# A change to a kernel

A Trainium2 kernel in raw Bass. Each change is traced through the code before it is run; then its result is given, and at the end why.

## The inputs

From the reference program:

~~~python
kernel_name = 'mk_xattn_ffn_d4_seqx_r8_3d54bd'
~~~

The reference program's inputs, by name, type and shape:

~~~text
x: float32 [4, 256, 128]
ctx_1024: float32 [4, 512, 128]
mask_BxS2_bf0: bool [4, 512]
L0_xattn_Wq: float32 [128, 1024]
L0_xattn_bq: float32 [1024]
L0_xattn_Wk: float32 [128, 1024]
L0_xattn_bk: float32 [1024]
L0_xattn_Wv: float32 [128, 1024]
L0_xattn_bv: float32 [1024]
L0_xattn_Wo: float32 [1024, 128]
L0_xattn_bo: float32 [128]
L0_ffn_W_r: float32 [128, 128]
L0_ffn_W_k: float32 [128, 128]
L0_ffn_W_v: float32 [128, 128]
L0_ffn_mu_r: float32 [128]
L0_ffn_mu_k: float32 [128]
L1_xattn_w_query: float32 [128, 16, 64]
L1_xattn_b_query: float32 [16, 1, 64]
L1_xattn_w_value: float32 [128, 16, 64]
L1_xattn_b_value: float32 [16, 1, 64]
L1_xattn_w_key: float32 [128, 16, 64]
L1_xattn_b_key: float32 [16, 1, 64]
L1_xattn_w_projection: float32 [16, 128, 64]
L1_xattn_b_projection: float32 [1, 128]
L1_ffn_g_info: float32 [12, 2, 128]
L1_ffn_W_qkv: float32 [128, 384]
L1_ffn_W_proj: float32 [128, 128]
L1_ffn_b_proj: float32 [128]
L2_ffn_enc_W: float32 [128, 256]
L2_ffn_enc_b: float32 [256]
L2_ffn_s2c_W: float32 [256, 64]
L2_ffn_s2c_b: float32 [64]
L2_ffn_rW1: float32 [64, 64]
L2_ffn_rb1: float32 [64]
L2_ffn_rW2: float32 [64, 8]
L2_ffn_rb2: float32 [8]
L2_ffn_We1: float32 [8, 64, 128]
L2_ffn_be1: float32 [8, 128]
L2_ffn_We2: float32 [8, 128, 64]
L2_ffn_be2: float32 [8, 64]
L2_ffn_c2s_W: float32 [64, 256]
L2_ffn_c2s_b: float32 [256]
L2_ffn_dec_W: float32 [256, 128]
L2_ffn_dec_b: float32 [128]
L2_ffn_ln_g: float32 [128]
L2_ffn_ln_b: float32 [128]
L3_xattn_Wq: float32 [128, 128]
L3_xattn_bq: float32 [128]
L3_xattn_Wk: float32 [128, 128]
L3_xattn_bk: float32 [128]
L3_xattn_Wv: float32 [128, 128]
L3_xattn_bv: float32 [128]
L3_xattn_Wo: float32 [128, 128]
L3_xattn_bo: float32 [128]
L3_ffn_Wg: float32 [128, 8]
L3_ffn_bg: float32 [8]
L3_ffn_W1: float32 [8, 128, 128]
L3_ffn_b1: float32 [8, 128]
L3_ffn_W2: float32 [8, 128, 128]
L3_ffn_b2: float32 [8, 128]
~~~

## The kernel

This version passes the check below. Parts that the changes do not touch are left out, as marked.

~~~python
from contextlib import ExitStack
import concourse.bass as bass
from concourse import mybir
F32 = mybir.dt.float32
BF16 = mybir.dt.bfloat16
U8 = mybir.dt.uint8
U32 = mybir.dt.uint32
ALU = mybir.AluOpType
ACT = mybir.ActivationFunctionType
AX = mybir.AxisListType
ds = bass.ds
P = 128
D = 128
B, L, S2 = 4, 256, 512
# ... lines 15 to 17 left out
HALFBANK, BANK = 256, 512
# ... lines 19 to 27 left out
C_OWN = 407
C_DIAG = 471
C_SUM = 983
C_ONE = 988
C_SEL = 1116
C_LAST = 1120
# ... lines 34 to 44 stand in the diff
class Kit:
    def __init__(self, nc, stack):
        self.nc, self.stack = nc, stack
        self.local = None
        self.stage_done = self.sem("stage_done")
    def sb(self, name, shape, dt=F32):
        return self.stack.enter_context(self.nc.sbuf_tensor(name, shape, dt))
    def lb(self, name, shape, dt=F32):
        return self.local.enter_context(self.nc.sbuf_tensor(name, shape, dt))
# ... lines 54 to 58 left out
class LayerNorm:
# ... lines 60 to 85 left out
    def vector_norm(self, v, n, src, dst):
        v.wait_ge(self.s_rstd, n + 1)
        v.wait_ge(self.s_mv, TILES * (n + 1))
        for t in range(TILES):
            v.tensor_scalar(dst[:, t, :], src[:, t, :], self.mv[:, t, 0:1], self.rstd[:, t:t + 1],
                            ALU.subtract, ALU.mult).then_inc(self.s_y, 1)
    def tensor_transpose(self, pe, n, m):
        for t in range(TILES):
            pe.wait_ge(self.s_y, TILES * n + t + 1)
            mm = pe.transpose(self.k.PS[:, self.TPS[t // 4], (t % 4) * P:(t % 4) * P + P], self.k.y[:, t, :], self.k.ident)
            if t % 4 == 3:
                mm.then_inc(self.s_tps, 1)
    def scalar_yT(self, act, m):
        for h in range(2):
            act.wait_ge(self.s_tps, 2 * m + h + 1)
            act.copy(self.k.yT[:, h * BANK:h * BANK + BANK], self.k.PS[:, self.TPS[h], :]).then_inc(self.s_yT, 1)
# ... lines 102 to 124 left out
class WideAttention:
    PAIRS, R, HD = B * 8, 8, 64
    S = ((0, 1), (2, 3))
    T, G = (4, 5), (6, 7)
# ... lines 129 to 162 left out
    def keys(self, qt):
# ... lines 164 to 169 left out
    def load_vo(self, sp, wv, bv, bo, wo):
        sp.dma_start(self.wv[:, :], wv).then_inc(self.wvo_in, 16)
        sp.dma_start(self.bv[:, :], bv.unsqueeze(0).to_broadcast((P, 8 * P))).then_inc(self.wvo_in, 16)
        sp.dma_start(self.bo[:, :], bo.unsqueeze(0).to_broadcast((P, P))).then_inc(self.wvo_in, 16)
# ... lines 174 to 177 left out
    def tensor(self, pe):
        k, w, PS, ident = self.k, self.w, self.k.PS, self.k.ident
# ... lines 180 to 265 left out
    def vector(self, v):
        k, w, PS = self.k, self.w, self.k.PS
# ... lines 268 to 272 left out
        def take_v(n):
            r = n % 8
            v.wait_ge(self.w.v_ps, self.n0 + n + 1)
            v.tensor_tensor(w.v[:, n % 2, 0:n_kt, :], PS[:, self.bank(("v", n)), 0:n_kt * P].rearrange("p (t d) -> p t d", t=n_kt),
                            self.bv[:, r * P:r * P + P].unsqueeze(1).to_broadcast((P, n_kt, P)), ALU.add).then_inc(self.w.v_sb, 1)
# ... lines 278 to 289 left out
        def repeat(n):
            v.wait_ge(self.w.iv_few, self.n0 + n + 1)
            v.tensor_copy(w.inv[:, n % 2, :, :].rearrange("p t (h f) -> p t h f", h=2),
                          w.inv_few[:, :, :].unsqueeze(3).to_broadcast((P, QT, 2, 64))).then_inc(self.w.iv, 1)
# ... lines 294 to 335 left out
    def scalar(self, act):
        w, PS = self.w, self.k.PS
        def take_k(n):
            act.wait_ge(self.w.k_ps, self.n0 + n + 1)
            act.activation(w.kT[:, n % 2, 0:self.most], PS[:, self.bank(("k", n)), 0:self.most], ACT.Identity,
                           bias=self.bk[:, n % 8:n % 8 + 1]).then_inc(self.w.k_sb, 1)
        def exponent(n, qt):
            act.wait_ge(self.w.mx, 2 * (self.n0 + n) + qt + 1)
            for h in range(2):
                act.activation(w.probs[:, qt, h, 0:self.keys(qt)], PS[:, self.S[qt][h], 0:self.keys(qt)], ACT.Exp,
                               bias=w.nmax[:, (2 * n + qt) % 4, h:h + 1], accum_out=w.sums[:, n % 2, qt, h:h + 1]).then_inc(self.w.ex, 1)
# ... lines 347 to 351 left out
        def take_spread(n):
            act.wait_ge(self.w.sp_ps, self.n0 + n + 1)
            act.copy(w.spread[:, n % 2, :], PS[:, self.bank(("t", n)), 0:L]).then_inc(self.w.sp_sb, 1)
# ... lines 355 to 371 left out
class ShiftMix:
# ... lines 373 to 390 left out
    def load(self, sp, wr, wk, wv, mu_r, mu_k):
        for i, w in enumerate((wr, wk, wv)):
            sp.dma_start(self.w_in[:, i, :], w).then_inc(self.loaded, 16)
        for i, m in enumerate((mu_r, mu_k)):
            sp.dma_start(self.mu[:, i:i + 1], m.unsqueeze(1)).then_inc(self.loaded, 16)
    def tensor(self, pe):
        PS = self.k.PS
# ... lines 398 to 420 left out
        PS = self.k.PS
# ... lines 422 to 445 left out
    def scalar(self, act):
        PS = self.k.PS
        for f in range(2):
            act.wait_ge(self.k_ps, f + 1)
            act.activation(self.kr[:, f * BANK:f * BANK + BANK], PS[:, 1 + f, :], ACT.Relu).then_inc(self.kr_sb, 1)
# ... lines 451 to 453 left out
class NarrowAttention:
    S, O, G = (0, 1, 2, 3), (4, 5), (6, 7)
# ... lines 456 to 461 left out
        self.keys = L if by_class else S2
# ... lines 463 to 473 left out
            self.mask = k.sb(n + "mask", [1, B * S2 // 4], U32)
# ... lines 475 to 617 left out
    def vector_find(self, v):
        cst = self.k.cst
# ... lines 620 to 644 left out
        v.tensor_tensor(dots, dots, self.ss[:, TILES * HEADS8:].unsqueeze(1).to_broadcast((P, TILES, HEADS8)), ALU.mult).then_inc(self.own, 1)
# ... lines 646 to 649 left out
        v.scalar_tensor_tensor(self.ends[:, 1, :], reg, -BIG, self.sim[:, :], ALU.mult, ALU.subtract).then_inc(self.own, 1)
# ... lines 651 to 655 left out
        v.tensor_scalar(self.ends_2[:, :], cst[0:2, C_ID:C_ID + 2], self.ends_1[:, 0:1], None, ALU.mult).then_inc(self.own, 1)
# ... lines 657 to 669 left out
        v.tensor_tensor(c[:, :, 3], reg, c[:, :, 0], ALU.subtract).then_inc(self.own, 1)
# ... lines 671 to 675 left out
        for dst, bank in ((self.cq, 2), (self.ck, 4)):
# ... lines 677 to 681 left out
    def vector(self, v):
        PS, cst, x = self.k.PS, self.k.cst, self.k.x
        v.wait_ge(self.loaded, self.n_loads)
        v.tensor_tensor(x[:, :, :], x[:, :, :], self.bo[:, :].unsqueeze(1).to_broadcast((P, TILES, P)), ALU.add).then_inc(self.x_add, 1)
# ... lines 686 to 724 left out
        def halve(b):
            v.wait_ge(self.nm, 2 * b + 2)
            v.wait_ge(self.rm_sb, b + 1)
            first = self.attT[:, :, 0:REG]
            v.scalar_tensor_tensor(first, first, 0.5, self.rout[:, b % 2, :, :], ALU.mult, ALU.add).then_inc(self.half, 1)
# ... lines 730 to 745 left out
        def register_normalise(b):
# ... lines 747 to 750 left out
            v.scalar_tensor_tensor(self.ratt[0:self.QR, :], PS[0:self.QR, self.bank(("rp", 0, b)), :], self.rinv[0:self.QR, 0:1],
                                   cst[0:self.QR, C_DIAG:C_DIAG + 4 * P], ALU.mult, ALU.mult).then_inc(self.rp_sb, 1)
# ... lines 753 to 798 left out
    def scalar(self, act):
        PS = self.k.PS
        def take_k(i, b):
# ... lines 802 to 805 left out
            if self.by_class:
                act.copy(self.kp[:, b % 3, 2 * i:2 * i + 2, :], bank.rearrange("p (t l) -> p t l", t=2)).then_inc(self.k_sb, 1)
            else:
                act.activation(self.kp[:, b % 3, i, :], bank, ACT.Identity, bias=self.bkp[:, i:i + 1]).then_inc(self.k_sb, 1)
        def take_v(i, b):
            act.wait_ge(self.v_ps, 2 * b + i + 1)
            act.copy(self.v[:, b % 2, i * BANK:i * BANK + BANK], PS[:, self.bank(("v", i, b)), :]).then_inc(self.v_sb, 1)
# ... lines 813 to 817 left out
        def take_o(i, b):
# ... lines 819 to 821 left out
            act.copy(self.o[:, i, :], PS[:, self.O[i], :]).then_inc(self.o_sb, 1)
        def repeat(b):
            act.wait_ge(self.iv_few, b + 1)
            act.copy(self.inv[:, :, :], self.inv_few[:, :].unsqueeze(2).to_broadcast((P, QT * HEADS8, 32))).then_inc(self.iv, 1)
# ... lines 826 to 831 left out
        def register_turned(b):
            act.wait_ge(self.rt_ps, b + 1)
            act.copy(self.rpT[:, :], PS[:, self.bank(("rt", 0, b)), 0:2 * self.QR]).then_inc(self.rt_sb, 1)
# ... lines 835 to 872 left out
    def tensor_find(self, pe):
        PS = self.k.PS
# ... lines 875 to 880 left out
        pe.transpose(PS[0:2, 2, 0:P], self.ends_p[:, :], self.k.ident).then_inc(self.reduced, 1)
        pe.wait_ge(self.own, 16)
        pe.matmul(PS[:, 3, 0:2], self.k.cst[0:2, C_ONE:C_ONE + P], self.ends_2[:, :], start=True, stop=True).then_inc(self.reduced, 1)
        pe.wait_ge(self.own, 25)
        for side, bank in ((0, 2), (2, 4)):
# ... lines 886 to 888 left out
    def tensor(self, pe):
        k, PS, cst, ident = self.k, self.k.PS, self.k.cst, self.k.ident
# ... lines 891 to 909 left out
        def keys(i, b):
# ... lines 911 to 1040 left out
        for b in range(-1, B):
# ... lines 1042 to 1065 left out
            if self.by_class:
                if now:
                    turned_scores(1, b)
                if far:
                    keys(0, b + 2)
                    keys(1, b + 2)
# ... lines 1072 to 1100 left out
            else:
                if far:
                    keys(2, b + 2)
                    keys(3, b + 2)
# ... lines 1105 to 1115 left out
        inverse_spread(0, B - 1)
        inverse_spread(1, B - 1)
        output(B - 1)
class Warping:
    LANES, E, H, HAND = 16, 32, 128, 2
    SLOTS = H + HAND * (LANES - 1)
# ... lines 1122 to 1128 stand in the diff
        self.k = k
        E, SLOTS, LANES, ROW = self.E, self.SLOTS, self.LANES, self.ROW
        self.aa = k.aa
# ... lines 1132 to 1144 stand in the diff
        self.fin = k.lb("w_crossing", [P, 4, ROW])
        self.least = k.lb("w_least", [P, 2])
        self.least_T = k.lb("w_least_turned", [P, 2, E])
# ... lines 1148 to 1169 stand in the diff
        for slot in range(SLOTS):
            for kind in ("min", "halo", "scan", "An"):
                if (kind == "halo" and not 1 <= slot <= SLOTS - self.HAND) or (kind == "An" and not slot):
                    continue
                n += 1
                self.after[kind, slot - (kind == "An")] = n
        self.after["An", SLOTS - 1] = n + 1
        n = 0
        for slot in reversed(range(SLOTS)):
            for kind in ("gate", "carry", "found"):
                if kind == "carry" and not self.HAND - 1 <= slot <= SLOTS - 2:
                    continue
                n += 1
                self.after[kind, slot] = n
    def scalar_aa(self, act):
        for p in range(self.LANES):
            act.activation(self.k.PS[:, 5, 0:D], self.k.ctxP[:, p, :], ACT.Square, accum_out=self.aa[:, p:p + 1]).then_inc(self.aa_sb, 1)
            act.wait_ge(self.aa_sb, p + 1)
    def pool_ones(self, pool):
# ... lines 1189 to 1195 stand in the diff
        PS, k, E, H = self.k.PS, self.k, self.E, self.H
        pe.wait_ge(k.ln.s_yT, self.yT_in)
        for h in range(8):
            if h == 1:
                pe.wait_ge(self.sq_done, 1)
                pe.wait_ge(self.filled, 4)
                for b in range(B):
                    mm = pe.matmul(PS[32 * b:32 * b + 32, 7, 0:L], self.ones[:, :], self.sq[:, b * L:b * L + L], start=True, stop=True)
# ... lines 1204 to 1206 left out
            for i in range(4):
                p = 4 * (h % 4) + i
                for b in range(B):
                    if h < 4:
                        rows, cols = k.ctxT[:, b, E * p:E * p + E], k.yT[:, b * L:b * L + H]
                    else:
# ... lines 1213 to 1229 stand in the diff
    def scalar_distances(self, act):
        act.wait_ge(self.k.ln.s_yT, self.yT_in)
        act.activation(self.sq[:, :], self.k.yT[:, :], ACT.Square).then_inc(self.sq_done, 1)
        act.wait_ge(self.filled, 4)
        for h in range(8):
            act.wait_ge(self.dist_done, 4 * h + 4)
# ... lines 1236 to 1295 stand in the diff
        v.memset(self.R[:, 1:1 + self.HAND, 0], self.FAR).then_inc(self.ready, 1)
        v.memset(self.Mn[:, :, self.E], self.FAR).then_inc(self.ready, 1)
        v.tensor_copy(self.Dz[:, :, self.E], k.cst[:, C_SENT:C_SENT + 1].to_broadcast((P, self.SLOTS))).then_inc(self.ready, 1)
        v.memset(self.step[:, 0:self.E], 1.0).then_inc(self.ready, 1)
        v.tensor_copy(self.step[:, self.E:], k.cst[:, C_STOP:C_STOP + 1]).then_inc(self.ready, 1)
        v.stream_shuffle(self.ctxR[:, :, :], k.ctxP[:, ::-1, :], mask=list(range(31, -1, -1))).then_inc(self.ready, 1)
        v.wait_ge(self.aa_sb, LANES)
        v.stream_shuffle(self.aa[:, LANES:2 * LANES], self.aa[:, 0:LANES][:, ::-1], mask=list(range(31, -1, -1))).then_inc(self.ready, 1)
        v.wait_ge(self.ready, 8)
        v.tensor_copy(self.R[:, 0, 0:1], k.cst[:, C_HALO:C_HALO + 1]).then_inc(self.ready, 1)
        v.wait_ge(self.bb_ps, 1)
        v.tensor_copy(self.bb[:, :], PS[:, 7, 0:L]).then_inc(self.ready, 1)
        v.wait_ge(self.ready, 10)
        for h in range(8):
# ... lines 1310 to 1312 left out
            bb = self.bb[:, 0:self.H] if h < 4 else self.bb[:, self.H:L]
            d2 = self.d2[:, h % 2, :].rearrange("p (i j) -> p i j", i=4)
            v.scalar_tensor_tensor(d2 if h < 4 else d2[:, :, ::-1], PS[:, h % 4, :].rearrange("p (i j) -> p i j", i=4), -2.0, bb.unsqueeze(1).to_broadcast((P, 4, self.H)),
                                   ALU.mult, ALU.add).then_inc(self.d2_done, 1)
            v.wait_ge(self.d2_done, h + 1)
            for i in range(4):
                v.tensor_scalar(d2[:, i, :], d2[:, i, :], self.aa[:, 4 * h + i:4 * h + i + 1], 0.0, ALU.add, ALU.max).then_inc(self.dist_done, 1)
    def vector_forward(self, v):
        E, HAND, SLOTS, R, Dz, Mn, after = self.E, self.HAND, self.SLOTS, self.R, self.Dz, self.Mn, self.after
# ... lines 1322 to 1325 left out
        cuts = (0, 16, 64, 112, SLOTS)
        for a, b in zip(cuts, cuts[1:]):
            v.transpose(Dz[:, a:b, 0:E], self.DL[:, a:b, :].rearrange("p s l -> p (s l)")).then_inc(self.ready, 1)
        v.wait_ge(self.ready, 14)
        def up_or_diagonal(s):
            v.tensor_tensor(self.An[:, s, :], R[:, s, 0:E], R[:, s + 1, 0:E], ALU.min).then_inc(self.fwd, 1)
        for s in range(SLOTS):
            if s:
                v.wait_ge(self.fwd, after["scan", s - 1])
            v.tensor_tensor(Mn[:, s % 2, 0:E], R[:, s, 0:E], R[:, s, upto], ALU.min).then_inc(self.fwd, 1)
            if 1 <= s <= SLOTS - HAND:
                v.stream_shuffle(R[:, s + HAND, 0:1], R[:, s, E + 1:], mask=above).then_inc(self.fwd, 1)
            v.wait_ge(self.fwd, after["min", s])
            v.tensor_tensor_scan(R[:, s + 1, 1:], Mn[:, s % 2, :], Dz[:, s, :], R[:, s + 1, 0:1], ALU.min, ALU.add).then_inc(self.fwd, 1)
            if s:
                up_or_diagonal(s - 1)
        v.wait_ge(self.fwd, after["scan", SLOTS - 1])
        up_or_diagonal(SLOTS - 1)
    def vector_cross(self, v):
        E, SLOTS, H, R, G, cst, n = self.E, self.SLOTS, self.H, self.R, self.G, self.k.cst, self.SLOTS - self.H + 1
        side, gap, total, at = (self.fin[:, i, 1:E + 1] for i in range(4))
        v.memset(G[:, :, E + 1], 0.0).then_inc(self.cross, 1)
        v.memset(self.gated[:, :, 0], 0.0).then_inc(self.cross, 1)
        v.tensor_tensor(self.ends[:, :, :], R[:, H:, 0:E + 1].rearrange("p s e -> p e s"),
                        cst[:, C_LAST:C_LAST + n].unsqueeze(1).to_broadcast((P, E + 1, n)), ALU.add).then_inc(self.cross, 1)
        v.wait_ge(self.cross, 3)
        v.tensor_reduce(self.fin[:, 2, 0:E + 1], self.ends[:, :, :], AX.X, ALU.min).then_inc(self.cross, 1)
        v.wait_ge(self.cross, 4)
        last, before = self.fin[:, 2, 1:E + 1], self.fin[:, 2, 0:E]
        v.tensor_tensor(side, last, before, ALU.min).then_inc(self.cross, 1)
        v.tensor_tensor(at, before, last, ALU.is_gt).then_inc(self.cross, 1)
        v.stream_shuffle(gap, last[:, ::-1], mask=list(range(31, -1, -1))).then_inc(self.cross, 1)
        v.wait_ge(self.cross, 7)
        v.scalar_tensor_tensor(total, side, cst[:, C_OTHER:C_OTHER + 1], gap, ALU.add, ALU.add).then_inc(self.cross, 1)
        v.tensor_tensor(at, at, cst[:, C_ROW:C_ROW + E], ALU.add).then_inc(self.cross, 1)
        v.wait_ge(self.cross, 8)
        v.tensor_reduce(self.least[:, 0:1], total, AX.X, ALU.min).then_inc(self.cross, 1)
        v.wait_ge(self.cross, 10)
        v.scalar_tensor_tensor(side, total, self.least[:, 0:1], at, ALU.is_equal, ALU.mult).then_inc(self.cross, 1)
        v.wait_ge(self.cross, 11)
        v.tensor_reduce(self.least[:, 1:2], side, AX.X, ALU.max).then_inc(self.cross, 1)
        v.wait_ge(self.cross, 12)
        for i in range(2):
            v.transpose(self.least_T[:, i, :], self.least[:, i:i + 1].to_broadcast((P, E))).then_inc(self.cross, 1)
        v.wait_ge(self.cross, 13)
        v.tensor_reduce(self.best[:, 0:1], self.least_T[:, 0, :], AX.X, ALU.min).then_inc(self.cross, 1)
        v.wait_ge(self.cross, 15)
        v.scalar_tensor_tensor(total, self.least_T[:, 0, :], self.best[:, 0:1], self.least_T[:, 1, :], ALU.is_equal, ALU.mult).then_inc(self.cross, 1)
        v.wait_ge(self.cross, 16)
        v.tensor_reduce(self.best[:, 1:2], total, AX.X, ALU.max).then_inc(self.cross, 1)
        v.wait_ge(self.cross, 17)
        v.tensor_scalar(side, cst[:, C_ROW:C_ROW + E], self.best[:, 1:2], cst[:, C_FLIP:C_FLIP + 1], ALU.is_lt, ALU.not_equal).then_inc(self.cross, 1)
        v.wait_ge(self.cross, 18)
        v.tensor_scalar(G[:, SLOTS, 1:E + 1], side, 2 * self.EXIT, None, ALU.mult).then_inc(self.cross, 1)
        v.wait_ge(self.cross, 19)
# ... lines 1381 to 1388 stand in the diff
            v.scalar_tensor_tensor(gated[:, s % 2, 1:], G[:, s + 1, 1:E + 1], self.EXIT + 0.5, self.key[:, s, :], ALU.is_gt, ALU.mult).then_inc(self.back, 1)
            if HAND - 1 <= s <= SLOTS - 2:
                v.stream_shuffle(G[:, s + 1 - HAND, E + 1:], G[:, s + 1, 0:1], mask=below).then_inc(self.back, 1)
            v.wait_ge(self.back, after["gate", s])
            v.tensor_tensor_scan(G[:, s, 0:E + 1][:, ::-1], self.step[:, :], gated[:, s % 2, :][:, ::-1], G[:, s, E + 1:], ALU.add, ALU.max).then_inc(self.back, 1)
# ... lines 1394 to 1406 stand in the diff
        self.norm = norm
        self.k = k
        NE, M, H = self.NE, self.M, self.H
        self.enc_w, self.enc_b = k.sb("moe_enc_w", [P, H]), k.sb("moe_enc_b", [P, 2])
        self.s2c_w, self.s2c_b = k.sb("moe_s2c_w", [P, 2, M]), k.sb("moe_s2c_b", [M, 1])
        self.r1_w, self.r1_b = k.sb("moe_router1_w", [M, 64]), k.sb("moe_router1_b", [64, 1])
# ... lines 1413 to 1415 left out
        self.c2s_w, self.c2s_b = k.sb("moe_c2s_w", [M, H]), k.sb("moe_c2s_b", [P, 2])
        self.dec_w, self.dec_b = k.sb("moe_dec_w", [P, 2, D]), k.sb("moe_dec_b", [1, D])
        self.ln_g, self.ln_b = k.sb("moe_ln_g", [P, D]), k.sb("moe_ln_b", [P, D])
# ... lines 1419 to 1450 left out
    def load(self, q, enc_W, enc_b, s2c_W, s2c_b, rW1, rb1, rW2, rb2, We1, be1, We2, be2, c2s_W, c2s_b, dec_W, dec_b, ln_g, ln_b):
        halves = lambda b: b.rearrange("(c p) -> p c", p=P)
        pairs = [(self.enc_w[:, :], enc_W), (self.enc_b[:, :], halves(enc_b)), (self.s2c_w[:, :, :], s2c_W.rearrange("(c p) m -> p c m", p=P)),
                 (self.s2c_b[:, :], s2c_b.unsqueeze(1)), (self.r1_w[:, :], rW1), (self.r1_b[:, :], rb1.unsqueeze(1)), (self.r2_w[:, :], rW2),
                 (self.r2_b[:, :], rb2.unsqueeze(0).to_broadcast((P, self.NE))), (self.e1_w[:, :, :], We1.rearrange("e m h -> m e h")),
# ... lines 1456 to 1464 left out
    def tensor(self, pe):
        PS, k, NE, M = self.k.PS, self.k, self.NE, self.M
# ... lines 1467 to 1477 left out
        for f in range(2):
            pe.wait_ge(self.by_v, f + 1)
            pe.matmul(PS[0:64, 6 + f, :], self.r1_w[:, :], self.contT[:, f * BANK:f * BANK + BANK], start=True, stop=True).then_inc(self.product, 1)
# ... lines 1481 to 1484 left out
        for i in range(16):
# ... lines 1486 to 1491 left out
            pe.matmul(PS[:, 1 + i % 4, :], self.e1_w[:, e, :], self.contT[:, f * BANK:f * BANK + BANK], start=True, stop=True).then_inc(self.product, 1)
# ... lines 1493 to 1528 left out
    V_OFT = V_E2 + 2 * TILES + 2
    def scalar(self, act):
        PS, k = self.k.PS, self.k
        halves = lambda f: slice(f * BANK, f * BANK + BANK)
        act.wait_ge(self.loaded, self.n_loads)
        for f in range(2):
            for c in range(2):
                act.wait_ge(self.product, 2 * f + c + 1)
                act.activation(self.encT[:, c, halves(f)], PS[:, 2 * f + c, :], ACT.Sigmoid, bias=self.enc_b[:, c:c + 1]).then_inc(self.by_a, 1)
        for f in range(2):
            act.wait_ge(self.product, self.P_R1 + f + 1)
            act.activation(self.tanhT[:, halves(f)], PS[0:64, 6 + f, :], ACT.Tanh, bias=self.r1_b[:, 0:1]).then_inc(self.by_a, 1)
        act.wait_ge(self.by_v, 5)
        act.activation(self.p[:, :, :], self.p[:, :, :], ACT.Exp).then_inc(self.by_a, 1)
        for i in range(0, 16, 2):
            act.wait_ge(self.product, self.P_E1 + i + 1)
            act.activation(self.hT[:, i // 2, halves(0)], PS[:, 1 + i % 4, :], ACT.Relu, bias=self.e1_b[:, i // 2:i // 2 + 1]).then_inc(self.by_a, 1)
        act.wait_ge(self.product, self.P_GT + 1)
        act.copy(self.gT[:, :].rearrange("p (f c) -> p f c", f=2), PS[0:self.NE, 6:8, :]).then_inc(self.by_a, 1)
        for f in range(2):
            for c in range(2):
                act.wait_ge(self.product, self.P_C2S + 2 * f + c + 1)
                act.activation(self.spT[:, c, halves(f)], PS[:, (3, 4, 5, 6)[2 * f + c], :], ACT.Sigmoid, bias=self.c2s_b[:, c:c + 1]).then_inc(self.by_a, 1)
# ... lines 1552 to 1554 left out
    def vector(self, v):
        PS, NE, M = self.k.PS, self.NE, self.M
# ... lines 1557 to 1622 left out
    def vector_add(self, v):
        k = self.k
        tiles = lambda a: a[:, :].unsqueeze(1).to_broadcast((P, TILES, D))
        first = self.V_OFT + 2
        v.wait_ge(k.ln.s_y, TILES * (self.norm + 2))
        v.tensor_tensor(k.y[:, :, :], k.y[:, :, :], tiles(self.ln_g), ALU.mult).then_inc(self.by_v, 1)
        v.wait_ge(self.by_v, first + 1)
        v.tensor_tensor(k.y[:, :, :], k.y[:, :, :], tiles(self.ln_b), ALU.add).then_inc(self.by_v, 1)
        v.wait_ge(self.by_v, first + 2)
        v.tensor_tensor(k.x[:, :, :], k.x[:, :, :], k.y[:, :, :], ALU.add)
class TopOneMoE:
    NE = 8
    def __init__(self, k, norm):
        self.yT_in = 2 * (norm + 1)
        self.k = k
        NE = self.NE
# ... lines 1639 to 1672 left out
        PS, k, NE = self.k.PS, self.k, self.NE
# ... lines 1674 to 1708 left out
    def scalar(self, act):
        PS = self.k.PS
# ... lines 1711 to 1713 left out
        for i in range(self.STEPS):
            act.wait_ge(self.product, self.p_hidden(i))
            act.activation(self.h[:, i % 8, (i // 8) * BANK:(i // 8) * BANK + BANK], PS[:, (3, 6)[i % 2], :], ACT.Gelu,
                           bias=self.b1[:, i % 8:i % 8 + 1]).then_inc(self.by_a, 1)
    def vector(self, v):
        PS, NE = self.k.PS, self.NE
# ... lines 1720 to 1766 left out
def build(nc, a, cst_d, out):
    with ExitStack() as stack:
        k = Kit(nc, stack)
        k.PS = stack.enter_context(nc.psum_tensor("PS", [P, 8, BANK], F32))
        k.cst = k.sb("constants", [P, C_END])
        k.ident = k.cst[:, C_ID:C_ID + P]
# ... lines 1773 to 1776 left out
        k.ctxP = k.sb("ctx_by_lane", [P, S2 // 32, D])
        k.aa = k.sb("context_squares", [P, S2 // 16])
        k.identb = k.sb("ident_bf16", [P, P], BF16)
# ... lines 1780 to 1804 left out
        with ExitStack() as k.local:
            l2x = Warping(k, 4)
# ... lines 1807 to 1818 left out
        def _(sp):
            sp.dma_start(k.x[:, :, :], a["x"].rearrange("b (t p) d -> p (b t) d", p=P)).then_inc(x_in, 16)
            sp.dma_start(k.cst[:, :], cst_d).then_inc(cst_in, 16)
# ... lines 1822 to 1827 left out
            bias = lambda n: a["L1_xattn_" + n].rearrange("n o h -> (n o h)")
            l1x.load_qk(sp, wide("w_query"), wide("w_key"), bias("b_query"), bias("b_key"))
            l1x.load_vo(sp, wide("w_value"), bias("b_value"), a["L1_xattn_b_projection"].rearrange("o d -> (o d)"), a["L1_xattn_w_projection"])
            for b in range(B):
                sp.dma_start(k.ctxP[32 * b:32 * b + 32, :, :], ctx[b].rearrange("(p e) d -> e p d", e=32)).then_inc(ctxP_in, 16)
            qkv = a["L1_ffn_W_qkv"]
            l1f.load(sp, qkv[:, 0:D], qkv[:, D:2 * D], qkv[:, 2 * D:3 * D], a["L1_ffn_W_proj"], a["L1_ffn_b_proj"], g=a["L1_ffn_g_info"][0, 0])
# ... lines 1835 to 1842 left out
        def _(pool):
# ... lines 1844 to 1848 left out
            pool.tensor_copy(k.identb[:, :], k.ident).then_inc(cast_done, 1)
            pool.tensor_copy(k.trib[:, :], k.cst[:, C_TRI:C_TRI + P]).then_inc(cast_done, 1)
            pool.tensor_copy(k.classb[:, :], k.cst[0:3, C_CLASS:C_CLASS + P + REG]).then_inc(cast_done, 1)
# ... lines 1852 to 1855 left out
            k.meet(pool, 1)
            ln.pool_rstd(pool, 2)
            l1f.pool_pad(pool)
            k.meet(pool, 2)
            ln.pool_rstd(pool, 3)
            l1f.pool_rows(pool)
# ... lines 1862 to 1870 stand in the diff
            l3x.pool_pad(pool)
            l3x.pool_rows(pool)
            ln.pool_rstd(pool, 6)
            k.meet(pool, 5)
            ln.pool_rstd(pool, 7)
            k.meet(pool, 6)
# ... lines 1877 to 1879 left out
        def _(pe):
# ... lines 1881 to 1883 left out
            for t in range(B * S2 // P):
                mm = pe.transpose(k.PS[:, t // 4, (t % 4) * P:(t % 4) * P + P], ctx_nat[:, t, :], k.ident)
# ... lines 1886 to 1895 left out
            ln.tensor_transpose(pe, 2, 2)
            l1x.tensor(pe)
            k.meet(pe, 2)
            ln.tensor_transpose(pe, 3, 3)
            l1f.tensor_find(pe)
            l1f.tensor(pe)
# ... lines 1902 to 1907 stand in the diff
            l2f.tensor(pe)
            k.meet(pe, 5)
            ln.tensor_transpose(pe, 7, 6)
            l3x.tensor(pe)
            k.meet(pe, 6)
            ln.tensor_transpose(pe, 8, 7)
# ... lines 1914 to 1916 left out
        def _(act):
# ... lines 1918 to 1920 left out
            for b in range(B):
                act.wait_ge(ctx_turned, b + 1)
                act.copy(k.ctxT[:, b, :], k.PS[:, b, :]).then_inc(ctx_sb, 1)
# ... lines 1924 to 1936 left out
            l2x.scalar_aa(act)
            l1f.scalar_find(act)
            act.activation(warm[:, :], prime, ACT.Exp)
            l1f.scalar(act)
            k.meet(act, 3)
            l2x.scalar_fill(act)
# ... lines 1943 to 1950 stand in the diff
            l2f.scalar(act)
            k.meet(act, 5)
            ln.scalar_yT(act, 6)
            act.activation(warm[:, :], prime, ACT.Exp)
            l3x.scalar(act)
            k.meet(act, 6)
# ... lines 1957 to 1960 left out
        def _(v):
# ... lines 1962 to 1982 left out
            l2x.vector_distances(v)
            l2x.vector_forward(v)
            l2x.vector_cross(v)
            l2x.vector_backward(v)
            l2x.vector_expand(v)
# ... lines 1988 to 2000 left out
            k.meet(v, 7)
def constants():
    import numpy as np
    c = np.zeros((P, C_END), dtype=np.float32)
    p = np.arange(P)
    c[:, C_ID:C_ID + P] = np.eye(P)
# ... lines 2007 to 2013 stand in the diff
    c[:, C_OTHER] = np.where(p % 32 >= 16, Warping.FAR, 0.0)
    for lane in range(32):
        row, mine = 32 * (lane % 16) + np.arange(32), p % 32 == lane
        c[mine, C_LAST:C_LAST + 31] = np.where(np.arange(31) == 2 * (lane % 16), 0.0, Warping.FAR)
        c[mine, C_HOLD:C_HOLD + 30] = np.where(np.arange(30) >= 2 * (lane % 16), 2 * Warping.EXIT, 0.0)
        c[mine, C_ROW:C_ROW + 32] = 2 * row + 0.5 if lane < 16 else 2 * (511 - row) + 2
# ... lines 2020 to 2035 left out
def kernel(**inputs):
# ... lines 2037 to 2048 left out
    cst = nc.dram_tensor("constants_dram", arrays["constants_dram"].shape, F32, kind="ExternalInput").ap()
    out = nc.dram_tensor("out_dram", (B, L, D), F32, kind="ExternalOutput").ap()
    build(nc, args, cst, out)
    r = run_bass_kernel_spmd(nc, [arrays], core_ids=[0])
    return r.results[0]["out_dram"]
~~~

## The check

Each version is built for the chip and then run in the instruction-level simulator with its race detector on. The run must end, and the outputs must be finite and agree with the reference within bounds. A version can fail by a data race, a semaphore race, a deadlock, NaN or inf, wrong values, a read of memory that it has not written, or a refusal by the build. The simulator fills memory that was never written with NaN and refuses most reads of bytes that still belong to an earlier tile. The race detector takes semaphore waits and drains, with what follows from them, as order. Queue order serves between TensorE's matmuls and transposes, except in the row-tile case below; on another engine it does not order a compute instruction's write after an earlier compute instruction's read, whatever the distance. It also counts as data races, when nothing orders them, two engines on one PSUM bank and 32-partition quadrant, reads included; two matmuls from different row tiles of one tiling mode into one bank and quadrant; and two Pool instructions in which different Q7 cores both read or both write the same 16 partitions, the cores being counted from each operand's start partition. A wait on an engine's compute instruction covers its earlier compute instructions. Most reads of SBUF or PSUM bytes last written under another tensor's name are refused, padding included.

## Change 1, to the kernel above

~~~diff
--- before.py
+++ after.py
@@ -34,11 +34,11 @@
 C_HOLD = 1151
 C_ROW = 1181
 C_EXIT = 1213
-C_SENT = 1217
-C_STOP = 1218
-C_OTHER = 1219
-C_ROUND = 1220
-C_END = 1348
+C_SENT = 1218
+C_STOP = 1219
+C_OTHER = 1220
+C_ROUND = 1221
+C_END = 1349
 REG = 5
 HEADS8, D8 = 16, 8
 SCALE8 = float(D8) ** -0.5
@@ -1122,7 +1122,6 @@
     ROW = E + 2
     FAR, STEEP, EXIT = 1e18, 2.0 ** 60, 1000.0
     KEY_CUTS = tuple(range(0, 145, 16)) + (152, SLOTS)
-    HOLDS = 3
     CELL_CUTS = (0, 8) + tuple(range(16, 145, 16)) + (SLOTS,)
     def __init__(self, k, norm):
         self.yT_in = 2 * (norm + 1)
@@ -1132,13 +1131,12 @@
         def phase(*buffers):
             with ExitStack() as place:
                 return [place.enter_context(k.nc.sbuf_tensor("w_" + n, s, d)) for n, s, d in buffers]
-        self.sq, self.d2, self.ctxTr = phase(("squares", [P, B * L], F32), ("d2", [P, 2, BANK], F32), ("ctxT_turned_round", [P, B, S2], F32))
-        self.parts = k.lb("w_context_parts", [P, 2, 3, LANES, D], BF16)
         self.bb = k.lb("w_bb", [P, L])
         self.ones = k.lb("w_ones", [P, E])
         self.step = k.lb("w_step", [P, E + 1])
-        self.diff = k.lb("w_differences", [P, 2, 16, E])
-        self.signs = k.lb("w_signs", [P, 2, 16, E], BF16)
+        self.minus = k.lb("w_minus_ident", [P, P])
+        self.scaled = k.lb("w_scaled_idents", [P, 3, P], BF16)
+        self.signs = k.lb("w_signs", [P, 2, 2, 16, E], BF16)
         self.late = k.lb("w_late_columns", [P, BANK])
         self.ctxR = k.lb("w_context_turned_round", [P, LANES, D])
         self.ends = k.lb("w_last_columns", [P, E + 1, SLOTS - self.H + 1])
@@ -1148,22 +1146,24 @@
         self.best = k.lb("w_best", [P, 2])
         self.Mn = k.lb("w_left_or_diagonal", [P, 2, E + 1])
         self.gated = k.lb("w_gated_keys", [P, 2, E + 1])
-        self.MT, = phase(("path_turned", [P, SLOTS, 2 * LANES], BF16))
+        self.MT, = phase(("path_turned", [P, SLOTS, 2 * LANES], F32))
         self.R = k.lb("w_R", [P, SLOTS + 1, ROW])
         self.Dz, = phase(("d_by_lane", [P, SLOTS, E + 1], F32))
         self.G = k.lb("w_found", [P, SLOTS + 1, ROW])
+        self.sq, self.d2, self.ctxTr = phase(("squares", [P, B * L], F32), ("d2", [P, 2, BANK], F32), ("ctxT_turned_round", [P, B, S2], F32))
         self.An = k.lb("w_up_or_diagonal", [P, SLOTS, E])
         self.DL = k.lb("w_distances", [P, SLOTS, 2 * LANES])
         self.key = self.DL
-        self.MH = self.An[:, 0:SLOTS // 2, :].bitcast(BF16).rearrange("p s (h e) -> p (s h) e", h=2)
+        self.MH = self.An
         s = k.sem
         self.filled, self.aa_sb, self.sq_done = s("w_filled"), s("w_aa_ready"), s("w_squares_done")
         self.bb_ps = s("w_bb_product")
         self.product, self.d2_done, self.dist_done, self.root_done = s("w_products"), s("w_d2_done"), s("w_clamped"), s("w_root_done")
         self.ready = s("w_forward_ready")
-        self.fwd, self.sided, self.cross, self.back, self.cells = (
-            s("w_forward_chain"), s("w_sides_taken"), s("w_crossing_steps"), s("w_backward_chain"), s("w_cells_done"))
-        self.keys, self.late_in, self.cast, self.rest = s("w_keys_steps"), s("w_late_columns_in"), s("w_part_cast"), s("w_rest_done")
+        self.fwd, self.sided, self.cross, self.back = (
+            s("w_forward_chain"), s("w_sides_taken"), s("w_crossing_steps"), s("w_backward_chain"))
+        self.late_in, self.differ, self.added, self.keyed = (
+            s("w_late_columns_in"), s("w_differences"), s("w_sides_added"), s("w_tables_written"))
         self.mt_done = s("w_mask_turned")
         self.after = {}
         n = 0
@@ -1189,7 +1189,10 @@
         pool.memset(self.ones[:, :], 1.0).then_inc(self.filled, 1)
     def scalar_fill(self, act):
         act.copy(self.ctxTr[:, :, :].rearrange("p b s -> p (b s)"), self.k.ctxT[:, :, :].rearrange("p b s -> p (b s)")[:, ::-1]).then_inc(self.filled, 1)
-        zero = self.k.cst[:, C_EXIT + 3:C_EXIT + 4]
+        ident, zero = self.k.ident, self.k.cst[:, C_EXIT + 4:C_EXIT + 5]
+        act.activation(self.minus[:, :], ident, ACT.Copy, scale=-1.0)
+        for i, scale in enumerate((self.EXIT, self.EXIT / 2, -1.0)):
+            act.activation(self.scaled[:, i, :], ident, ACT.Copy, scale=scale)
         for a, b in ((0, self.HAND * (self.LANES - 1)), (self.H, self.SLOTS)):
             act.copy(self.DL[:, a:b, :].rearrange("p s l -> p (s l)"), zero.to_broadcast((P, (b - a) * 2 * self.LANES))).then_inc(self.filled, 1)
     def tensor_distances(self, pe):
@@ -1213,17 +1216,53 @@
                         rows, cols = self.ctxTr[:, B - 1 - b, E * p:E * p + E], k.yT[:, b * L + H:b * L + L]
                     mm = pe.matmul(PS[32 * b:32 * b + 32, h % 4, i * H:i * H + H], rows, cols, start=True, stop=True)
             mm.then_inc(self.product, 1)
+    def tensor_keys(self, pe):
+        PS, R, E, ident = self.k.PS, self.R, self.E, self.k.ident
+        cuts = tuple(zip(self.KEY_CUTS, self.KEY_CUTS[1:]))
+        def differ(n):
+            a, b = cuts[n]
+            pe.wait_ge(self.fwd, self.after["An", b - 1])
+            if n >= 2:
+                pe.wait_ge(self.sided, 2 * n - 2)
+            for k in range(2):
+                bank = PS[:, 2 * (n % 2) + k, 0:(b - a) * E].rearrange("p (s e) -> p s e", e=E)
+                pe.matmul(bank, ident, self.An[:, a:b, :], start=True, stop=False)
+                pe.matmul(bank, self.minus[:, :], R[:, a:b, 1 - k:1 - k + E], start=False, stop=True).then_inc(self.differ, 1)
+        def add(n):
+            a, b = cuts[n]
+            pe.wait_ge(self.sided, 2 * n + 2)
+            if n >= 2:
+                pe.wait_ge(self.keyed, n - 1)
+            bank = PS[:, 4 + n % 2, 0:(b - a) * E].rearrange("p (s e) -> p s e", e=E)
+            pe.matmul(bank, self.scaled[:, 0, :], self.signs[:, n % 2, 0, 0:b - a, :], start=True, stop=False)
+            mm = pe.matmul(bank, self.scaled[:, 1, :], self.signs[:, n % 2, 1, 0:b - a, :], start=False, stop=a < self.H)
+            if a >= self.H:
+                hold = self.k.cst[:, C_HOLD + a - self.H:C_HOLD + b - self.H].unsqueeze(2).to_broadcast((P, b - a, E))
+                mm = pe.matmul(bank, ident, hold, start=False, stop=True)
+            mm.then_inc(self.added, 1)
+        differ(0)
+        for n in range(1, len(cuts)):
+            differ(n)
+            add(n - 1)
+        add(len(cuts) - 1)
+    def tensor_cells(self, pe):
+        PS, E = self.k.PS, self.E
+        first = len(self.KEY_CUTS) - 1
+        for n, (a, b) in enumerate(zip(self.CELL_CUTS[-2::-1], self.CELL_CUTS[:0:-1]), first):
+            pe.wait_ge(self.sided, 2 * n + 2)
+            pe.wait_ge(self.keyed, n - 1)
+            bank = PS[:, 4 + n % 2, 0:(b - a) * E].rearrange("p (s e) -> p s e", e=E)
+            pe.matmul(bank, self.k.identb[:, :], self.signs[:, n % 2, 0, 0:b - a, :], start=True, stop=False)
+            pe.matmul(bank, self.scaled[:, 2, :], self.signs[:, n % 2, 1, 0:b - a, :], start=False, stop=True).then_inc(self.added, 1)
     def tensor_expand(self, pe):
         PS, H = self.k.PS, self.H
-        pe.wait_ge(self.cast, 6)
         pe.wait_ge(self.mt_done, 2)
-        for side in (1, 0):
+        for side, context in ((1, self.ctxR), (0, self.k.ctxP)):
             for p in range(self.LANES):
                 first = self.HAND * p
                 for b in range(B):
-                    for i in range(3):
-                        mm = pe.matmul(PS[:, b if side else 4 + b, 0:D], self.MT[32 * b:32 * b + 32, first:first + H, self.LANES * side + p],
-                                       self.parts[32 * b:32 * b + 32, side, i, p, :], start=(p == 0 and i == 0), stop=(p == self.LANES - 1 and i == 2))
+                    mm = pe.matmul(PS[:, b if side else 4 + b, 0:D], self.MT[32 * b:32 * b + 32, first:first + H, self.LANES * side + p],
+                                   context[32 * b:32 * b + 32, p, :], start=(p == 0), stop=(p == self.LANES - 1))
             mm.then_inc(self.product, 1)
         pe.wait_ge(self.late_in, 1)
         pe.matmul(PS[:, 0, :], self.k.cst[:, C_ROUND:C_ROUND + P], self.late[:, :], start=True, stop=True).then_inc(self.product, 1)
@@ -1236,60 +1275,39 @@
             lanes = bass.AP(tensor=self.DL, offset=4 * h * 1 + self.HAND * 2 * self.LANES * (4 * h % 16),
                             ap=[[self.SLOTS * 2 * self.LANES, P], [self.HAND * 2 * self.LANES + 1, 4], [2 * self.LANES, self.H]])
             act.activation(lanes, self.d2[:, h % 2, :].rearrange("p (i j) -> p i j", i=4), ACT.Sqrt).then_inc(self.root_done, 1)
-    def scalar_split(self, act):
-        parts = self.parts
-        act.wait_ge(self.ready, 8)
-        for i in range(3):
-            for side, left in ((0, self.k.ctxP), (1, self.ctxR)):
-                if i:
-                    act.wait_ge(self.rest, 2 * (i - 1) + side + 1)
-                act.copy(parts[:, side, i, :, :], left[:, :, :]).then_inc(self.cast, 1)
+    def scalar_keys(self, act):
+        PS, E, signs, cst = self.k.PS, self.E, self.signs, self.k.cst
+        cuts = tuple(zip(self.KEY_CUTS, self.KEY_CUTS[1:]))
+        def sign(n):
+            a, b = cuts[n]
+            for k in range(2):
+                act.wait_ge(self.differ, 2 * n + k + 1)
+                bank = PS[:, 2 * (n % 2) + k, 0:(b - a) * E].rearrange("p (s e) -> p s e", e=E)
+                act.activation(signs[:, n % 2, k, 0:b - a, :], bank, ACT.Sign, bias=cst[:, C_EXIT + k:C_EXIT + k + 1],
+                               scale=self.STEEP).then_inc(self.sided, 1)
+        def write(n):
+            a, b = cuts[n]
+            act.wait_ge(self.added, n + 1)
+            bank = PS[:, 4 + n % 2, 0:(b - a) * E].rearrange("p (s e) -> p s e", e=E)
+            act.activation(self.key[:, a:b, :], bank, ACT.Copy, bias=1.5 * self.EXIT).then_inc(self.keyed, 1)
+        sign(0)
+        for n in range(1, len(cuts)):
+            sign(n)
+            write(n - 1)
+        write(len(cuts) - 1)
+    def scalar_cells(self, act):
+        PS, E, G, signs, cst = self.k.PS, self.E, self.G, self.signs, self.k.cst
+        first = len(self.KEY_CUTS) - 1
+        for n, (a, b) in enumerate(zip(self.CELL_CUTS[-2::-1], self.CELL_CUTS[:0:-1]), first):
+            act.wait_ge(self.back, self.after["found", a])
+            for k, found in ((0, G[:, a + 1:b + 1, 1:E + 1]), (1, G[:, a:b, 2:])):
+                act.activation(signs[:, n % 2, k, 0:b - a, :], found, ACT.Sign, bias=cst[:, C_EXIT + 2 + k:C_EXIT + 3 + k]).then_inc(self.sided, 1)
+            act.wait_ge(self.added, n + 1)
+            bank = PS[:, 4 + n % 2, 0:(b - a) * E].rearrange("p (s e) -> p s e", e=E)
+            act.activation(self.MH[:, a:b, :], bank, ACT.Copy, scale=0.5).then_inc(self.keyed, 1)
     def scalar_late(self, act):
         act.wait_ge(self.product, 9)
         act.copy(self.late[:, :].rearrange("p (b d) -> p b d", b=B), self.k.PS[:, 0:B, 0:D]).then_inc(self.late_in, 1)
-    def pool_keys(self, pool):
-        R, diff = self.R, self.diff
-        n = 0
-        for a, b in zip(self.KEY_CUTS, self.KEY_CUTS[1:]):
-            pool.wait_ge(self.fwd, self.after["An", b - 1])
-            if n:
-                pool.wait_ge(self.keys, 3 * n)
-            for k, other in ((0, R[:, a:b, 1:self.E + 1]), (1, R[:, a:b, 0:self.E])):
-                pool.tensor_tensor(diff[:, k, 0:b - a, :], self.An[:, a:b, :], other, ALU.subtract).then_inc(self.keys, 1)
-            n += 1
-            pool.wait_ge(self.sided, 2 * n)
-            pool.tensor_tensor(self.key[:, a:b, :], diff[:, 0, 0:b - a, :], diff[:, 1, 0:b - a, :], ALU.add).then_inc(self.keys, 1)
-            if a >= self.H:
-                pool.wait_ge(self.keys, 3 * n)
-                hold = self.k.cst[:, C_HOLD + a - self.H:C_HOLD + b - self.H]
-                pool.tensor_tensor(self.key[:, a:b, :], self.key[:, a:b, :], hold.unsqueeze(2).to_broadcast((P, b - a, self.E)),
-                                   ALU.add).then_inc(self.cells, 1)
-    def scalar_keys(self, act):
-        for n, (a, b) in enumerate(zip(self.KEY_CUTS, self.KEY_CUTS[1:])):
-            left, diag = self.diff[:, 0, 0:b - a, :], self.diff[:, 1, 0:b - a, :]
-            act.wait_ge(self.keys, 3 * n + 1)
-            act.activation(left, left, ACT.Relu, scale=self.STEEP).then_inc(self.sided, 1)
-            act.wait_ge(self.keys, 3 * n + 2)
-            act.activation(diag, diag, ACT.Relu, bias=self.k.cst[:, C_EXIT:C_EXIT + 1], scale=self.STEEP).then_inc(self.sided, 1)
-    def scalar_signs(self, act):
-        E, G, signs = self.E, self.G, self.signs
-        cuts = tuple(zip(self.CELL_CUTS, self.CELL_CUTS[1:]))[::-1]
-        for n, (a, b) in enumerate(cuts):
-            act.wait_ge(self.back, self.after["found", a])
-            if n:
-                act.wait_ge(self.cells, self.HOLDS + n)
-            act.activation(signs[:, 0, 0:b - a, :], G[:, a + 1:b + 1, 1:E + 1], ACT.Sign, bias=self.k.cst[:, C_EXIT + 1:C_EXIT + 2]).then_inc(self.sided, 1)
-            act.activation(signs[:, 1, 0:b - a, :], G[:, a:b, 2:], ACT.Sign, bias=self.k.cst[:, C_EXIT + 2:C_EXIT + 3]).then_inc(self.sided, 1)
-    def pool_rest(self, pool):
-        for i in range(2):
-            for side, left in ((0, self.k.ctxP), (1, self.ctxR)):
-                pool.wait_ge(self.cast, 2 * i + side + 1)
-                pool.tensor_tensor(left[:, :, :], left[:, :, :], self.parts[:, side, i, :, :], ALU.subtract).then_inc(self.rest, 1)
-    def pool_cells(self, pool):
-        cuts = tuple(zip(self.CELL_CUTS, self.CELL_CUTS[1:]))[::-1]
-        for n, (a, b) in enumerate(cuts):
-            pool.wait_ge(self.sided, 2 * (len(self.KEY_CUTS) - 1) + 2 * n + 2)
-            pool.tensor_tensor(self.MH[:, a:b, :], self.signs[:, 0, 0:b - a, :], self.signs[:, 1, 0:b - a, :], ALU.subtract).then_inc(self.cells, 1)
     def vector_distances(self, v):
         PS, k, LANES = self.k.PS, self.k, self.LANES
         v.memset(self.R[:, 0, :], self.FAR).then_inc(self.ready, 1)
@@ -1381,8 +1399,7 @@
     def vector_backward(self, v):
         E, HAND, SLOTS, G, gated, after = self.E, self.HAND, self.SLOTS, self.G, self.gated, self.after
         below = list(range(1, 32)) + [0]
-        v.wait_ge(self.keys, 3 * (len(self.KEY_CUTS) - 1))
-        v.wait_ge(self.cells, self.HOLDS)
+        v.wait_ge(self.keyed, len(self.KEY_CUTS) - 1)
         for s in reversed(range(SLOTS)):
             if s < SLOTS - 1:
                 v.wait_ge(self.back, after["found", s + 1])
@@ -1394,13 +1411,13 @@
     def vector_expand(self, v):
         cuts = (self.SLOTS, 96, 0)
         for n, (b, a) in enumerate(zip(cuts, cuts[1:])):
-            v.wait_ge(self.cells, self.HOLDS + tuple(reversed(self.CELL_CUTS)).index(a))
+            v.wait_ge(self.keyed, len(self.KEY_CUTS) - 1 + self.CELL_CUTS[::-1].index(a))
             v.transpose(self.MT[:, a:b, :].rearrange("p s l -> p (s l)"), self.MH[:, a:b, :].rearrange("p s e -> p (s e)")).then_inc(self.mt_done, 1)
         x, PS = self.k.x, self.k.PS
         v.wait_ge(self.product, 10)
-        v.scalar_tensor_tensor(x[:, 0::2, :], PS[:, 4:8, 0:D], 0.5, x[:, 0::2, :], ALU.mult, ALU.add)
+        v.tensor_tensor(x[:, 0::2, :], x[:, 0::2, :], PS[:, 4:8, 0:D], ALU.add)
         v.wait_ge(self.product, 11)
-        v.scalar_tensor_tensor(x[:, 1::2, :], PS[:, 0, :].rearrange("p (b d) -> p b d", b=B), 0.5, x[:, 1::2, :], ALU.mult, ALU.add)
+        v.tensor_tensor(x[:, 1::2, :], x[:, 1::2, :], PS[:, 0, :].rearrange("p (b d) -> p b d", b=B), ALU.add)
 class SpikingMoE:
     NE, M, H = 8, 64, 256
     def __init__(self, k, norm):
@@ -1862,9 +1879,6 @@
             k.meet(pool, 3)
             ln.pool_rstd(pool, 4)
             l2x.pool_ones(pool)
-            l2x.pool_keys(pool)
-            l2x.pool_rest(pool)
-            l2x.pool_cells(pool)
             k.meet(pool, 4)
             ln.pool_rstd(pool, 5)
             l2f.pool_ones(pool)
@@ -1902,6 +1916,8 @@
             k.meet(pe, 3)
             ln.tensor_transpose(pe, 4, 4)
             l2x.tensor_distances(pe)
+            l2x.tensor_keys(pe)
+            l2x.tensor_cells(pe)
             l2x.tensor_expand(pe)
             k.meet(pe, 4)
             ln.tensor_transpose(pe, 5, 5)
@@ -1943,8 +1959,7 @@
             ln.scalar_yT(act, 4)
             l2x.scalar_distances(act)
             l2x.scalar_keys(act)
-            l2x.scalar_split(act)
-            l2x.scalar_signs(act)
+            l2x.scalar_cells(act)
             l2x.scalar_late(act)
             k.meet(act, 4)
             ln.scalar_yT(act, 5)
@@ -2007,7 +2022,7 @@
     c[:, C_TRI:C_TRI + P] = np.where(p[None, :] <= p[:, None], 0.0, -BIG)
     c[:, C_HALO] = np.where(p % 16 == 0, 0.0, Warping.FAR)
     c[:, C_FLIP] = p % 32 >= 16
-    c[:, C_EXIT:C_EXIT + 3] = Warping.EXIT, -Warping.EXIT - 0.5, -Warping.EXIT + 0.5
+    c[:, C_EXIT:C_EXIT + 4] = -0.5, 0.5, -Warping.EXIT - 0.5, -Warping.EXIT + 0.5
     c[p, C_ROUND + 127 - p] = 1.0
     c[:, C_SENT] = np.where(p % 16 == 15, Warping.FAR, 0.0)
     c[:, C_STOP] = np.where(p % 16 == 0, -1e38, 1.0)
~~~

### Trace

1. The diff, hunk by hunk.
- Constants: `C_SENT` to `C_END` move up one; `C_EXIT` gains a column.
- `HOLDS` is dropped.
- Buffers: the `squares`/`d2`/`ctxT_turned_round` phase moves to just before `An`. `parts` and `diff` go; `minus`, `scaled` and a doubled `signs` arrive. `MT` becomes F32 and `MH` is now `An`.
- Semaphores: `cells`, `keys`, `cast`, `rest` go; `differ`, `added`, `keyed` arrive.
- `scalar_fill` writes the scaled identities.
- PE gains `tensor_keys` (banks 0-3 and 4-5) and `tensor_cells` (banks 4-5). `tensor_expand` reads F32 contexts.
- ACT gains new `scalar_keys` and `scalar_cells`. The Pool functions go.
- `vector_backward` and `vector_expand` wait on `keyed`; the final 0.5 is dropped.
- The call lists and the `C_EXIT` values change.

2. Constants. `C_EXIT` = 1213 and four values fill 1213..1216. `zero` is column 1217, never assigned in the printed lines of a `np.zeros` array, and `C_SENT` = 1218. `C_ROUND` = 1221, plus 128 is 1349 = `C_END`. No overlap.

3. Does the moved phase buffer alias something live? SLOTS = 128 + 2*15 = 158. The phase is 4096 + 4096 + 8192 = 16384 bytes; `An` is 158*32*4 = 20224, so only `An` lies over it. `An` is first written in `vector_forward`. By then `sq` was consumed (`v.wait_ge(self.bb_ps, 1)`). `ctxTr` fed the products that the distances came from. `d2` is read by the Sqrt activations, whose output `DL` the transposes need. The `root_done` and `product` waits are in lines left out (1310-1312, 1322-1325) that the diff does not touch; the old `DL` and PSUM reads needed them too. `An[:, a:b, :]` is fully rewritten before PE reads it, so no read meets the old name.

4. `MT` in F32 is 158*32*4 = 20224 bytes, over `R` of 159*34*4 = 21624. Its writer waits `keyed` 15 and then 22, which follow every PE `differ` read of `R`. `vector_cross` read `R` earlier and waited on `cross`. `Dz` over `G` is unchanged. Space: 24576 + 4096 bytes leave, while 512 + 768 + 2048 arrive, so the local area shrinks.

5. Are `minus` and `scaled` written before PE reads them without an increment of their own? They precede the two `DL` copies on ACT. `filled` reaches 4 only from ctxTr, two copies and `pool_ones`, and PE ran `pe.wait_ge(self.filled, 4)`. A wait on a compute instruction covers its engine's earlier compute instructions, so they are covered. 1000, 500 and -1 are exact in bf16.

6. `tensor_keys`, first trips. KEY_CUTS has 12 entries, so 11 cuts of at most 16 slots: 16*32 = 512 fp32, one bank.
- `differ(0)` waits for An[15] and writes banks 0 and 1. Old readers of those banks are the vector distance ops, which precede the `fwd` increments.
- `differ(1)` writes banks 2 and 3. `add(0)` waits `sided` 2 and writes bank 4.
- `differ(2)` waits `sided` 2: sign(0) has read banks 0 and 1.
- Middle, n = 6: `differ` waits `sided` 10 = sign(4) complete; `add(6)` waits `sided` 14 and `keyed` 5 = write(4), the last reader of bank 4.
- Last, n = 10: `add` waits `sided` 22 and `keyed` 9 = write(8).

7. Is `signs[n%2]` overwritten while PE reads it? sign(n) waits `differ` 2n+1. PE issues `add(n-2)` before `differ(n)`, and the Trainium skill's TensorE page has matmuls complete in program order. That closes the reuse.

8. Deadlock? ACT runs sign(0), sign(1), write(0), sign(2), write(1). write(0) needs `add(0)`, which needs only sign(0). `add(2)` needs write(0), and `differ(3)` needs sign(1). Each need points to an earlier entry of the other queue, so no cycle forms.

9. Are the operands legal? fp32 pairs with fp32 and bf16 with bf16, all into fp32 PSUM. Hold columns for a = 128, 144, 152 use offsets 0..29 of `C_HOLD`, exactly its width. `stop=a < self.H` leaves the group open until the hold matmul closes it. ACT reads PSUM and writes SBUF. Copy takes an immediate bias.

10. Can identity matmuls spread NaN across partitions? Every partition's `An` and R columns 0..32 must be finite. R slot 0 is memset, column 0 of slots 1-2 is memset, slots 3-158 get the shuffle for s = 1..156, and columns 1..33 come from scans. Even 158 sentinels of 1e18 stay finite, and times 2^60 that is 1.8e38, below the fp32 maximum. 0 times finite adds 0, and An + (-R) rounds like a subtraction.

11. Key values. sign0 = Sign(STEEP*(An-left) - 0.5), sign1 = Sign(STEEP*(An-diag) + 0.5). Up: -1000-500+1500 = 0. Diagonal: -1000+500+1500 = 1000. Left: 2000 or 3000. The gate needs above 1000.5: left gives it at once, diagonal after one `step`, up never. The old left value was merely a huge number, and the running count adds at most about 512 below the threshold. Hold adds 2000, still "left". Meaning is kept.

12. `tensor_cells`. CELL_CUTS has 12 entries; the reversed pairs are (144,158), ..., (0,8), n = 11..21. n = 11: `sided` 24 = 22 + 2, bank 5, `keyed` 10 = write(9), its previous reader. n = 12: bank 4, `keyed` 11. n = 21: `sided` 44, `keyed` 20. ACT writes signs[1] at n = 11 after `added` 11 in write(10), past `add(9)`. Biases are C_EXIT+2 = -1000.5 and C_EXIT+3 = -999.5, as before. `G` reads are gated by `after["found", a]`; later carries land below slot a.

13. `MH` = `An` is written after `added` 12, past all `differ` reads. The value is 0.5*(s0-s1), so dropping the final 0.5 balances.

14. Vector waits. Backward: `keyed` 11, all key writes. Expand: index(96) = 4, giving 15; index(0) = 11, giving 22, the exact total. The fp32 transposes have the same form as the forward ones.

15. `tensor_expand` lost `cast`. What orders the contexts? `ctxR` is written by Vector before `mt_done`; `ctxP` was read by the same Vector queue to make it. Row tile b goes to bank b or 4+b, so no two row tiles share a bank. ACT's last reads of banks 0-5 precede `keyed` 22 and so `mt_done` 2. Sides pair as the old parts did. `product` still reaches 9, 10, 11.

16. Removed Pool blocks: Pool goes from `pool_ones` to `meet(4)`; no remaining printed wait names a removed semaphore. Each new semaphore has a single producing engine.

17. Weighing: no fault was found. The riskiest new access is the reuse of `signs` and banks 4-5 across the key/cell boundary, closed by `act.wait_ge(self.added, n + 1)` and `pe.wait_ge(self.keyed, n - 1)`. Some doubt stays on fp32 identity-matmul exactness and the left-out waits. The forecast is a pass.

Verdict before the run: it passes the check (chance of passing: 86 in 100).

### Result

The version passed the check. It also gave the right result on a Trainium2 chip.

## Why change 1 passed

A near version failed with a data race:

~~~text
RaceCondition: Single-core race (core 0)
WRITE(w_context_turned_round) without proper synchronization with prior op WRITE(w_ctxT_turned_round) which is Activation instruction #601, but this WRITE is only synchronized with Activation instructions through #600.
Prior Instruction I-7097 : ACT TensorCopy wait:S[stage_done]>=16 out=[dt.float32@w_ctxT_turned_round_set:[[2048, 128], [1, 2048]]] in=[dt.float32@ctxT_set+2047:[[2048, 128], [-1, 2048]]]  update:S[w_filled]++1
[cut]
~~~

From that version to this one:

~~~diff
--- before.py
+++ after.py
@@ -1132,5 +1132,4 @@
             with ExitStack() as place:
                 return [place.enter_context(k.nc.sbuf_tensor("w_" + n, s, d)) for n, s, d in buffers]
-        self.sq, self.d2, self.ctxTr = phase(("squares", [P, B * L], F32), ("d2", [P, 2, BANK], F32), ("ctxT_turned_round", [P, B, S2], F32))
         self.bb = k.lb("w_bb", [P, L])
         self.ones = k.lb("w_ones", [P, E])
@@ -1152,4 +1151,5 @@
         self.Dz, = phase(("d_by_lane", [P, SLOTS, E + 1], F32))
         self.G = k.lb("w_found", [P, SLOTS + 1, ROW])
+        self.sq, self.d2, self.ctxTr = phase(("squares", [P, B * L], F32), ("d2", [P, 2, BANK], F32), ("ctxT_turned_round", [P, B, S2], F32))
         self.An = k.lb("w_up_or_diagonal", [P, SLOTS, E])
         self.DL = k.lb("w_distances", [P, SLOTS, 2 * LANES])
~~~

The easiest place to break is the `phase(...)` overlay. `phase` enters and leaves its own `ExitStack`, so whatever is allocated next takes the bytes of `sq`, `d2` and `ctxTr` (4096 + 4096 + 8192 = 16384).

The old order put `parts` there, 2\*3\*16\*128\*2 = 24576 bytes, which covered them whole. This change removes `parts`. The near version kept `phase` first. Sizes from `bb` through `late` sum to 8708 bytes without padding, so `ctxR` spans about 8708 to 16900 and falls on `ctxTr` at 8192 to 16384.

`v.stream_shuffle(self.ctxR[:, :, :], ...)` comes early in `vector_distances`, with no printed wait just before it that covers the `ctxTr` copy. The message names exactly that pair, `w_context_turned_round` over `w_ctxT_turned_round`, with Activation #601 needed and #600 covered.

Here `phase` stands just before `self.An = k.lb(...)`. `An` takes 158\*32\*4 = 20224 bytes and covers all 16384. Its first write is in `vector_forward`, after the distance products were consumed and after `v.wait_ge(self.bb_ps, 1)`. The wait after the last Sqrt read of `d2` is likely in left-out lines. The rule, from the check and the message, is that a compute instruction's write off TensorE over shared bytes needs a semaphore path or a drain that orders it after the earlier accesses.

The trace in hindsight. The forecast was right. Step 3 decided it: it placed 16384 bytes of phase buffers under the 20224 bytes of `An` and dated the first `An` write to `vector_forward`. It did not ask what the old position would now have overlaid. Step 3 rested on left-out lines for the end of the Sqrt reads of `d2`; the simulator pass settles that these are ordered for the race detector. The result also settles the doubts of step 17, fp32 identity matmuls and unseen waits, for the check's inputs. The chip's right result is a separate run and supports the values there.

To carry over. When a change removes or resizes a buffer allocated right after a closed `phase(...)` scope, add up the bytes again and find which tensor now covers each phase buffer. Then check that whichever of the two is used later has its first write ordered by a wait or a drain after the other's last access.
